# A change to a kernel

A Trainium2 kernel in Tile for eight cores. Each change is traced through the code before it is run; then its result is given, and at the end why.

## The inputs

From the reference program:

~~~python
kernel_name = 'mk_seq_preln_d1_jaxref_r8_46ca5b'
~~~

The reference program's inputs, by name, type and shape, before any split over the cores:

~~~text
L0_attn_x: bfloat16 [8, 512, 128]
L0_attn_Wk: bfloat16 [128, 128]
L0_attn_bk: bfloat16 [128]
L0_attn_Wv: bfloat16 [128, 512]
L0_attn_bv: bfloat16 [512]
L0_attn_Wf: bfloat16 [512, 128]
L0_attn_bf: bfloat16 [128]
L0_ffn_w_q: bfloat16 [128, 512]
L0_ffn_w_k: bfloat16 [128, 512]
L0_ffn_w_gate: bfloat16 [128, 64]
L0_ffn_value_experts: bfloat16 [8, 8, 128, 64]
L0_ffn_output_experts: bfloat16 [8, 8, 64, 128]
~~~

## The kernel

This version passes the check below.

~~~python
from concourse import mybir
F32 = mybir.dt.float32
BF = mybir.dt.bfloat16
HF = mybir.dt.float16
ALU = mybir.AluOpType
ACT = mybir.ActivationFunctionType
AX = mybir.AxisListType
def input_shard_spec():
    return {"L0_attn_x": (("core_a", "core_b", "hbm"), None, None)}
class Plan:
    HOP = 0.19
    def __init__(self, slots):
        self.busy = {e: [] for e in "ADG"}
        self.pe = 0.0
        self.work = {}
        self.slots = {k: [0.0] * n for k, n in slots.items()}
        self.ev = {}
        self.streams = []
    def when(self, *names):
        return max((self.ev.get(n, INF) for n in names), default=0.0)
    def peek(self, eng, cost, after):
        t = after
        for a, b in self.busy[eng]:
            if t + cost <= a:
                break
            t = max(t, b)
        return t
    def op(self, eng, cost, after):
        t = self.peek(eng, cost, after)
        self.busy[eng].append((t, t + cost))
        self.busy[eng].sort()
        return t + cost + self.HOP
    def chain(self, after, *ops):
        for eng, cost in ops:
            after = self.op(eng, cost, after)
        return after
    def rush(self, after, *ops):
        for eng, cost in ops:
            self.op(eng, cost, after)
            after += 0.25 + cost + self.HOP
        return after
    def best(self, after, lean=0.0, **cost):
        e = min(cost, key=lambda e: self.peek(e, cost[e], after) + cost[e] - (lean if e == "G" else 0.0))
        return e, self.op(e, cost[e], after)
    def take(self, tag):
        self.slots[tag].remove(min(self.slots[tag]))
    def give(self, tag, t):
        self.slots[tag].append(t)
    def add(self, prio, gen):
        self.streams.append([prio, gen, next(gen)])
    def start_of(self, req):
        t = max(req[0]() if callable(req[0]) else req[0], self.pe)
        need = {}
        for tag in req[2]:
            need[tag] = need.get(tag, 0) + 1
        for tag, n in need.items():
            have = sorted(self.slots[tag])
            t = max(t, have[n - 1] if len(have) >= n else INF)
        return t
    def run_pe(self, t, cost):
        while cost > 1e-9:
            w = int((t + 8.7) // 3.413)
            slow = 1.6 if w > 4 and self.work.get(w - 1, 0.0) < 1.57 else 1.0
            part = min(cost, ((w + 1) * 3.413 - 8.7 - t) / slow + 1e-6)
            self.work[w] = self.work.get(w, 0.0) + part
            t += part * slow
            cost -= part
        return t
    def run(self):
        while self.streams:
            at = [(self.start_of(x[2]), x[0]() if callable(x[0]) else x[0], i) for i, x in enumerate(self.streams)]
            first = min(at)[0]
            assert first < INF, "no stream can go on"
            t, _, i = min((a for a in at if a[0] <= first + 0.03), key=lambda a: a[1])
            x = self.streams[i]
            for tag in x[2][2]:
                self.take(tag)
            self.pe = self.run_pe(t, x[2][1])
            try:
                x[2] = x[1].send(self.pe + self.HOP)
            except StopIteration:
                del self.streams[i]
INF = float("inf")
PRIO = {
    "pre": [1.54, -0.45, -0.19, 3.24],
    "scores1": -0.98,
    "values1": 2.67,
    "post1": [0.62, 0.62, 0.62, 1.58],
    "qk2": [2.27, 1.9, 1.82, -0.69],
    "values2": [1.25, 2.25, 2.42, 2.13],
    "scores2": [2.86, 2.73, 1.92, 2.98],
    "attend2": [3.65, 2.71, 1.42, 3.01],
    "out2": [2.28, 1.19, 0.25, 3.14],
}
START = [0.0, 5, 5, 7.78]
GELU = {0: [0], 1: [1], 2: [2], 3: [3]}
RS_MIN, RS_MAX = 1e-30, 1e25
def kernel(tc, ins, outs):
    nc = tc.nc
    out = outs[0]
    x_d = ins["L0_attn_x"]
    NT = 4
    gdram = [nc.dram_tensor(f"gate_rows{t}", [64, 128], BF) for t in range(NT)]
    from contextlib import ExitStack
    with ExitStack() as es:
        cst = es.enter_context(tc.sbuf_pool(name="cst", bufs=1))
        per = es.enter_context(tc.sbuf_pool(name="per", bufs=1))
        gp = es.enter_context(tc.sbuf_pool(name="gp", bufs=3))
        g1p = es.enter_context(tc.sbuf_pool(name="g1p", bufs=1))
        wk = es.enter_context(tc.sbuf_pool(name="wk", bufs=2))
        pp = es.enter_context(tc.sbuf_pool(name="pp", bufs=8))
        p2p = es.enter_context(tc.sbuf_pool(name="p2p", bufs=10))
        yp = es.enter_context(tc.sbuf_pool(name="yp", bufs=3))
        ps_sc = es.enter_context(tc.psum_pool(name="ps_sc", bufs=2))
        ps_py = es.enter_context(tc.psum_pool(name="ps_py", bufs=3))
        ps_a1 = es.enter_context(tc.psum_pool(name="ps_a1", bufs=3))
        warm_in = cst.tile([128, 512], BF, name="warm_in")
        nc.gpsimd.memset(warm_in[:].bitcast(F32), 0.0)
        def warm(n):
            wt = ps_sc.tile([128, 512], F32, name="warm", tag="sc")
            for _ in range(n):
                nc.tensor.matmul(wt[:], warm_in[:, 0:128], warm_in[:], start=True, stop=True)
        xb = cst.tile([128, NT, 128], BF, name="xb")
        nc.sync.dma_start(out=xb[:, 0, :], in_=x_d[0, 0:128, :])
        nc.sync.dma_start(out=xb[:, 1:NT, :], in_=x_d[0, 128:512, :].rearrange("(t p) d -> p t d", p=128))
        Wk = cst.tile([128, 128], BF, name="Wk")
        nc.scalar.dma_start(out=Wk[:], in_=ins["L0_attn_Wk"][:, :])
        Wv = cst.tile([128, 512], BF, name="Wv")
        nc.sync.dma_start(out=Wv[:], in_=ins["L0_attn_Wv"][:, :])
        bias = cst.tile([128, 768], BF, name="bias")
        nc.gpsimd.memset(bias[:], 0.0)
        nc.scalar.dma_start(out=bias[0:1, 0:128], in_=ins["L0_attn_bk"][:].unsqueeze(0))
        nc.scalar.dma_start(out=bias[0:1, 128:640], in_=ins["L0_attn_bv"][:].unsqueeze(0))
        nc.scalar.dma_start(out=bias[0:1, 640:768], in_=ins["L0_attn_bf"][:].unsqueeze(0))
        e0 = cst.tile([128, 128], BF, name="e0")
        nc.vector.memset(e0[:], 0.0)
        nc.vector.memset(e0[0:1, :], 1.0)
        Wf = cst.tile([128, 4, 128], BF, name="Wf")
        Wf32 = cst.tile([128, 4, 128], F32, name="Wf32")
        Wg = cst.tile([128, 64], BF, name="Wg")
        nc.sync.dma_start(out=Wg[:], in_=ins["L0_ffn_w_gate"][:, :])
        nc.sync.dma_start(out=Wf[:], in_=ins["L0_attn_Wf"][:, :].rearrange("(c p) d -> p c d", p=128))
        Wq2 = cst.tile([128, 512], BF, name="Wq2")
        nc.sync.dma_start(out=Wq2[:], in_=ins["L0_ffn_w_q"][:, :])
        Wk2 = cst.tile([128, 512], BF, name="Wk2")
        nc.sync.dma_start(out=Wk2[:], in_=ins["L0_ffn_w_k"][:, :])
        VE = cst.tile([128, 8, 8, 64], BF, name="VE")
        for e in range(8):
            nc.sync.dma_start(out=VE[:, :, e, :], in_=ins["L0_ffn_value_experts"][e, :, :, :].rearrange("h d k -> d h k"))
        OE = cst.tile([128, 4, 8, 128], BF, name="OE")
        for h in range(8):
            nc.sync.dma_start(
                out=OE[64 * (h % 2) : 64 * (h % 2) + 64, h // 2, :, :],
                in_=ins["L0_ffn_output_experts"][:, h, :, :].rearrange("e k d -> k e d"),
            )
        ones_f = cst.tile([128, 128], F32, name="ones_f")
        nc.vector.memset(ones_f[:], 1.0)
        id_f = cst.tile([128, 128], F32, name="id_f")
        nc.gpsimd.affine_select(
            out=id_f[:], in_=ones_f[:], pattern=[[-1, 128]], compare_op=ALU.is_equal, fill=0.0, base=0, channel_multiplier=1
        )
        id_h = cst.tile([128, 128], HF, name="id_h")
        nc.vector.tensor_copy(id_h[:], id_f[:])
        id_b = cst.tile([128, 128], BF, name="id_b")
        nc.vector.tensor_copy(id_b[:], id_f[:])
        neg4 = cst.tile([128, 4, 128], BF, name="neg4")
        nc.vector.memset(neg4[:].rearrange("p a q -> p (a q)"), 0.0)
        nc.gpsimd.affine_select(
            out=neg4[:], in_=neg4[:], pattern=[[0, 4], [1, 128]], compare_op=ALU.is_ge, fill=-1e30, base=0, channel_multiplier=-1
        )
        mhalf = cst.tile([128, NT], F32, name="mhalf")
        nc.vector.memset(mhalf[:], -0.5)
        QM = [per.tile([128, 4, 4, 128], HF, name=f"QM{t}") for t in range(NT)]
        qM2 = [per.tile([128, 4, 2, 128], BF, name=f"qM2_{t}") for t in range(NT)]
        zero = cst.tile([128, 256], F32, name="zero")
        nc.vector.memset(zero[:], 0.0)
        nc.vector.memset(QM[0][:].rearrange("p s j q -> p (s j q)").bitcast(F32), 0.0)
        for t in (1, 3):
            nc.scalar.copy(
                QM[t][:].rearrange("p s j q -> p (s j q)").bitcast(F32).rearrange("p (a b) -> p a b", a=4),
                zero[:].unsqueeze(1).to_broadcast([128, 4, 256]),
            )
        KT = per.tile([128, NT, 4, 128], HF, name='KT')
        Qx = [per.tile([128, 16, 4, 8], HF, name=f"Qx{t}") for t in range(NT)]
        Kx = [per.tile([128, 16, 4, 8], HF, name=f"Kx{t}") for t in range(NT)]
        Vh = [per.tile([128, 16, 33], BF, name=f"Vh{t}") for t in range(NT)]
        Vl = [per.tile([128, 16, 32], BF, name=f"Vl{t}") for t in range(NT)]
        V2 = [per.tile([128, 8, 65], BF, name=f"V2_{t}") for t in range(NT)]
        def pads(t):
            nc.gpsimd.memset(Qx[t][:, :, 3, :], 0.0)
            nc.gpsimd.memset(Kx[t][:, :, 3, :], 0.0)
            nc.gpsimd.memset(Vh[t][:, :, 32:33], 1.0)
            nc.gpsimd.memset(V2[t][:, :, 64:65], 1.0)
        kT2 = [per.tile([128, 4, 128], BF, name=f"kT2_{t}") for t in range(NT)]
        x2T_ = [per.tile([128, 2, 128], HF, name=f"x2T{t}") for t in range(NT)]
        gm_ = [per.tile([128, 8, 8], BF, name=f"gm{t}") for t in range(NT)]
        gmB = [None] * NT
        xx1 = [per.tile([128, 128], F32, name=f"xx1_{t}") for t in range(NT)]
        xn = [per.tile([128, 128], F32, name=f"xn{t}") for t in range(NT)]
        own = [per.tile([128, 128], BF, name=f"own{t}") for t in range(NT)]
        every = [per.tile([128, 8, 128], BF, name=f"every{t}") for t in range(NT)]
        late = {}
        def rstd_of(var, n, tag):
            ve = wk.tile([128, n], F32, name=f"ve_{tag}", tag=f"ve_{tag}")
            nc.vector.tensor_scalar(ve[:], var, 1e-5, None, op0=ALU.add)
            r = wk.tile([128, n], F32, name=f"r_{tag}", tag=f"r_{tag}")
            late["r23"] = nc.gpsimd.tensor_tensor(r[:], ve[:], mhalf[:, 0:n], op=ALU.pow)
            return r
        o1 = per.tile([128, NT, 16, 32], F32, name="o1")
        o2 = [per.tile([128, 8, 64], BF, name=f"o2_{t}") for t in range(NT)]
        RS = per.tile([128, NT, 24], F32, name="RS")
        mv1 = per.tile([128, NT, 2], F32, name="mv1")
        SLOTS = {"sc": 2, "a1": 3, "py": 3, "p": 8, "p2": 10}
        pl = Plan(SLOTS)
        safe = False
        def queue():
            return nc.gpsimd if safe else nc.sync
        def copier(e):
            return {"A": nc.scalar.copy, "D": nc.vector.tensor_copy}[e]
        def mm(n):
            return max(n / 1.95, 25) / 1000 + 0.003
        def ln1(ts):
            for t in ts:
                st = wk.tile([128, 6], F32, name="st", tag="st")
                nc.vector.bn_stats(st[:], xb[:, t, :])
                nc.vector.bn_aggr(mv1[:, t, :], st[:])
            return rstd_of(mv1[:, ts[0] : ts[-1] + 1, 1], len(ts), f"ln1{ts[0]}")
        def prologue(t, r1, t0):
            yield t0, 0.0, []
            pads(t)
            x1 = wk.tile([128, 128], F32, name="x1", tag="x1")
            if t == 1:
                with tc.issue_after(late["kt", 0].ins):
                    nc.vector.tensor_scalar(x1[:], xb[:, t, :], mv1[:, t, 0:1], r1, op0=ALU.subtract, op1=ALU.mult)
            else:
                nc.vector.tensor_scalar(x1[:], xb[:, t, :], mv1[:, t, 0:1], r1, op0=ALU.subtract, op1=ALU.mult)
            qx = Qx[t][:]
            xs = wk.tile([128, 2, 128], HF, name="xs", tag="xs")
            nc.vector.tensor_copy(xs[:, 0, :], x1[:])
            nc.vector.tensor_tensor(xs[:, 1, :], x1[:], xs[:, 0, :], op=ALU.subtract)
            xhv = xs[:, 0, :].rearrange("p (h d) -> p h d", d=8)
            if t:
                pl.op("G", 0.38, t0 + 0.5)
            cp = nc.vector.tensor_copy if t == 0 else nc.gpsimd.tensor_copy
            cp(qx[:, :, 0:2, :], xhv.unsqueeze(2).to_broadcast([128, 16, 2, 8]))
            late["qx", t] = cp(qx[:, :, 2, :], xs[:, 1, :].rearrange("p (h d) -> p h d", d=8))
            nc.gpsimd.tensor_tensor(xx1[t][:], x1[:], xb[:, t, :], op=ALU.add)
            if t == 0:
                tc.no_sync_barrier()
            tx = pl.chain(t0, ("D", 0.6))
            tq = pl.chain(tx, ("D", 0.23) if t == 0 else ("G", 0.57))
            e = yield tx, 2 * mm(128), ["py"]
            pt = ps_py.tile([128, 2, 128], HF, name="pt", tag="py")
            nc.tensor.transpose(pt[:, 0, :], xs[:, 0, :], id_h[:])
            nc.tensor.transpose(pt[:, 1, :], xs[:, 1, :], id_h[:])
            x1T = wk.tile([128, 2, 128], HF, name="x1T", tag="x1T")
            who, tT = pl.best(e, A=0.264, D=0.2)
            copier(who)(x1T[:], pt[:])
            pl.give("py", tT)
            e = yield max(tq, 0), 4 * mm(128), ["py"]
            qs = qx.rearrange("p (s j) a d -> p s (j a d)", s=4)
            pq = ps_py.tile([128, 4, 128], HF, name="pq", tag="py")
            for s in range(4):
                nc.tensor.transpose(pq[:, s, :], qs[:, s, :], id_h[:])
            if t < 2:
                d = e
                for j in range(4):
                    who, tj = pl.best(e, A=0.478, D=0.331)
                    copier(who)(QM[t][32 * j : 32 * j + 32, :, j, :], pq[32 * j : 32 * j + 32, :, :])
                    d = max(d, tj)
                pl.give("py", d)
                pl.ev["QM", t] = d
            else:
                QT = wk.tile([128, 4, 128], HF, name="QT", tag="QT")
                who, d = pl.best(e, A=0.478, D=0.331)
                copier(who)(QT[:], pq[:])
                pl.give("py", d)
                for j in range(4):
                    nc.sync.dma_start(out=QM[t][32 * j : 32 * j + 32, :, j, :], in_=QT[32 * j : 32 * j + 32, :, :])
                pl.ev["QM", t] = d + 3.0
            e = yield tT, 3 * mm(128), ["py"]
            pk = ps_py.tile([128, 128], F32, name="pk", tag="py")
            nc.tensor.matmul(pk[:], x1T[:, 0, :], Wk[:], start=True, stop=False)
            nc.tensor.matmul(pk[:], x1T[:, 1, :], Wk[:], start=False, stop=False)
            nc.tensor.matmul(pk[:], e0[:], bias[:, 0:128], start=False, stop=True)
            kx = Kx[t][:]
            pkv = pk[:].rearrange("p (h d) -> p h d", d=8)
            nc.vector.tensor_copy(kx[:, :, 0:4:2, :], pkv.unsqueeze(2).to_broadcast([128, 16, 2, 8]))
            late["kx", t] = nc.vector.tensor_tensor(kx[:, :, 1, :], pkv, kx[:, :, 0, :], op=ALU.subtract)
            tk = pl.chain(e, ("D", 0.56))
            pl.give("py", tk)
            pl.ev["kx", t] = tk
            if t == 0:
                warm(5)
            e = yield tk, 4 * mm(128), ["py"]
            ks = kx.rearrange("p (s j) a d -> p s (j a d)", s=4)
            pk2 = ps_py.tile([128, 4, 128], HF, name="pk2", tag="py")
            for s in range(4):
                nc.tensor.transpose(pk2[:, s, :], ks[:, s, :], id_h[:])
            who, d = pl.best(e, A=0.478, D=0.331) if t else ("D", pl.op("D", 0.331, e))
            late["kt", t] = copier(who)(KT[:, t, :, :], pk2[:])
            pl.give("py", d)
            pl.ev["KT", t] = d
            e = yield tT, 3 * mm(512), ["py"]
            pv = ps_py.tile([128, 512], F32, name="pv", tag="py")
            nc.tensor.matmul(pv[:], x1T[:, 0, :], Wv[:], start=True, stop=False)
            nc.tensor.matmul(pv[:], x1T[:, 1, :], Wv[:], start=False, stop=False)
            nc.tensor.matmul(pv[:], e0[:], bias[:, 128:640], start=False, stop=True)
            pvv = pv[:].rearrange("p (h d) -> p h d", d=32)
            nc.scalar.copy(Vh[t][:, :, 0:32], pvv)
            nc.vector.tensor_tensor(Vl[t][:], pvv, Vh[t][:, :, 0:32], op=ALU.subtract)
            d = pl.chain(e, ("A", 0.478), ("D", 0.602))
            pl.give("py", d)
            pl.ev["V", t] = d
        units = []
        for t in range(NT):
            for u in range(2):
                for kb in [t] + list(range(t)):
                    for ss in range(2):
                        units.append((t, u, kb, ss))
        P = {}
        def scores1():
            for n, (t, u, kb, ss) in enumerate(units):
                e = yield (lambda t=t, kb=kb: pl.when(("QM", t), ("KT", kb))), mm(512) * (1 + (kb == t)), ["sc", "p"]
                s_ = 2 * u + ss
                sc = ps_sc.tile([128, 4, 128], F32, name="sc", tag="sc")
                nc.tensor.matmul(sc[:], KT[:, kb, s_, :], QM[t][:, s_, :, :], start=True, stop=kb != t)
                if kb == t:
                    nc.tensor.matmul(sc[:], id_b[:], neg4[:], start=False, stop=True)
                p = pp.tile([128, 4, 128], F32, name="p", tag="p")
                nc.scalar.activation(p[:], sc[:], ACT.Exp)
                x = pl.op("A", 0.478, e)
                pl.give("sc", x)
                hi = p[:].bitcast(BF).rearrange("p h (q two) -> p h q two", two=2)[:, :, :, 1]
                lo = pp.tile([128, 4, 128], BF, name="lo", tag="lo")
                who, d = pl.best(x, D=0.602, G=1.217, lean=0.5)
                (nc.gpsimd if who == "G" else nc.vector).tensor_tensor(lo[:], p[:], hi, op=ALU.subtract)
                P[n] = (hi, lo)
                pl.ev["lo", n] = d
        def values1():
            acc = None
            for n, (t, u, kb, ss) in enumerate(units):
                first = kb == t and ss == 0
                lastkb = kb == (t - 1 if t else 0)
                e = yield (lambda n=n, kb=kb: pl.when(("lo", n), ("V", kb))), 12 * 0.028, ["a1"] if first else []
                hi, lo = P.pop(n)
                if first:
                    acc = ps_a1.tile([128, 8, 33], F32, name="acc", tag="a1")
                for j in range(4):
                    h = 8 * u + 4 * ss + j
                    a = 4 * ss + j
                    nc.tensor.matmul(acc[:, a, :], hi[:, j, :], Vh[kb][:, h, :], start=first and j == 0, stop=False, skip_group_check=True)
                    nc.tensor.matmul(acc[:, a, 0:32], hi[:, j, :], Vl[kb][:, h, :], start=False, stop=False, skip_group_check=True)
                for j in range(4):
                    h = 8 * u + 4 * ss + j
                    a = 4 * ss + j
                    nc.tensor.matmul(acc[:, a, :], lo[:, j, :], Vh[kb][:, h, :], start=False, stop=lastkb, skip_group_check=True)
                pl.give("p", e)
                if lastkb and ss == 1:
                    rs = RS[:, t, 8 * u : 8 * u + 8]
                    nc.vector.reciprocal(rs, acc[:, :, 32])
                    nc.vector.tensor_tensor(
                        o1[:, t, 8 * u : 8 * u + 8, :], acc[:, :, 0:32], rs.unsqueeze(2).to_broadcast([128, 8, 32]), op=ALU.mult
                    )
                    d = pl.chain(e, ("D", 0.45))
                    pl.give("a1", d)
                    if u == 1:
                        pl.ev["o1", t] = d
                        if t in last_of:
                            start_post(last_of[t])
        last_of = GELU
        def start_post(ts):
            n = len(ts)
            g = g1p.tile([128, n, 4, 128], F32, name="g", tag=f"g{ts[0]}")
            nc.scalar.activation(
                g[:].rearrange("p t c n -> p (t c n)"), o1[:, ts[0] : ts[-1] + 1, :, :].rearrange("p t h d -> p (t h d)"), ACT.Gelu
            )
            d = pl.op("A", 1.283 + 0.5 * n + 1.283, pl.when(*[("o1", t) for t in ts])) - 1.283
            for i, t in enumerate(ts):
                pl.add(PRIO["post1"][t], post1(t, g[:, i, :, :], d))
        wf_ready = []
        def post1(t, g, t0):
            if not wf_ready:
                wf_ready.append(late.get(("qx", 3), late["qx", 1]))
                with tc.issue_after(wf_ready[0].ins):
                    nc.gpsimd.tensor_copy(Wf32[:], Wf[:])
            if not safe:
                with tc.issue_after(wf_ready[0].ins):
                    nc.gpsimd.memset(qM2[t][:].rearrange("p c j q -> p (c j q)").bitcast(F32), 0.0)
            e = yield t0, 4 * 0.135, ["py"]
            with tc.high_priority():
                pg = ps_py.tile([128, 4, 128], F32, name="pg", tag="py")
                for c in range(4):
                    nc.tensor.transpose(pg[:, c, :], g[:, c, :], id_f[:])
                gT = wk.tile([128, 4, 128], F32, name="gT", tag="gT")
                who, d = pl.best(e, A=0.478, D=0.598)
                copier(who)(gT[:], pg[:])
                pl.give("py", d)
            e = yield d, 1.0, ["py"]
            with tc.high_priority():
                pw = ps_py.tile([128, 128], F32, name="pw", tag="py")
                nc.tensor.matmul(pw[:], e0[:], bias[:, 640:768], start=True, stop=False)
                for c in range(4):
                    nc.tensor.matmul(pw[:], gT[:, c, :], Wf32[:, c, :], start=False, stop=c == 3)
                nc.vector.tensor_tensor(xn[t][:], pw[:], xx1[t][:], op=ALU.add)
                st = wk.tile([128, 6], F32, name="st2", tag="st")
                nc.vector.bn_stats(st[:], xn[t][:])
                mv = wk.tile([128, 2], F32, name="mv2", tag="mv2")
                nc.vector.bn_aggr(mv[:], st[:])
                r = rstd_of(mv[:, 1:2], 1, "ln2")
                x2 = wk.tile([128, 128], F32, name="x2", tag="x2")
                nc.vector.tensor_scalar(x2[:], xn[t][:], mv[:, 0:1], r[:], op0=ALU.subtract, op1=ALU.mult)
                x2s = wk.tile([128, 2, 128], HF, name="x2s", tag="x2s")
                nc.vector.tensor_copy(x2s[:, 0, :], x2[:])
                nc.vector.tensor_tensor(x2s[:, 1, :], x2[:], x2s[:, 0, :], op=ALU.subtract)
                pl.give("py", pl.op("D", 0.2, e))
                d = pl.rush(e, ("D", 0.75), ("G", 0.5), ("D", 0.7))
            e = yield d, 2 * mm(128), ["py"]
            with tc.high_priority():
                pt = ps_py.tile([128, 2, 128], HF, name="pt2", tag="py")
                nc.tensor.transpose(pt[:, 0, :], x2s[:, 0, :], id_h[:])
                nc.tensor.transpose(pt[:, 1, :], x2s[:, 1, :], id_h[:])
                x2T = x2T_[t]
                who, d = pl.best(e, A=0.264, D=0.2)
                copier(who)(x2T[:], pt[:])
                pl.give("py", d)
                pl.ev["x2T", t] = d
            e = yield d, 2 * mm(64), ["py"]
            with tc.high_priority():
                lg = ps_py.tile([128, 8, 8], F32, name="lg", tag="py")
                lgf = lg[:].rearrange("p h e -> p (h e)")
                nc.tensor.matmul(lgf, x2T[:, 0, :], Wg[:], start=True, stop=False)
                nc.tensor.matmul(lgf, x2T[:, 1, :], Wg[:], start=False, stop=True)
                lmax = wk.tile([128, 8], F32, name="lmax", tag="lmax")
                nc.vector.tensor_reduce(lmax[:], lg[:], axis=AX.X, op=ALU.max)
                th = wk.tile([128, 8], F32, name="th", tag="th")
                nc.scalar.activation(th[:], lmax[:], ACT.Tanh, scale=0.5)
                oh = wk.tile([128, 8, 8], F32, name="oh", tag="oh")
                nc.vector.tensor_tensor(oh[:], lg[:], lmax[:].unsqueeze(2).to_broadcast([128, 8, 8]), op=ALU.is_equal)
                gt = wk.tile([128, 8], F32, name="gt", tag="gt")
                nc.vector.tensor_scalar(gt[:], th[:], 0.5, 0.5, op0=ALU.mult, op1=ALU.add)
                gm = gm_[t]
                nc.vector.tensor_tensor(gm[:], oh[:], gt[:].unsqueeze(2).to_broadcast([128, 8, 8]), op=ALU.mult)
                d = pl.rush(e, ("D", 0.13))
                pl.give("py", d + 0.2)
                d = pl.rush(d, ("A", 0.1), ("D", 0.3))
                pl.ev["gm", t] = d
            e = yield d, mm(128), ["py"]
            with tc.high_priority():
                pgm = ps_py.tile([64, 128], BF, name="pgm", tag="py")
                nc.tensor.transpose(pgm[:], gm[:].rearrange("p h e -> p (h e)"), id_b[:])
                gmT = wk.tile([64, 128], BF, name="gmT", tag="gmT")
                nc.vector.tensor_copy(gmT[:], pgm[:])
                d = pl.op("D", 0.13, e)
                pl.give("py", d)
                queue().dma_start(out=gdram[t][:, :], in_=gmT[:])
                gmB[t] = gp.tile([128, 4, 8, 128], BF, name=f"gmB{t}", tag="gmB")
                for h2 in range(2):
                    src = gdram[t][:, :].rearrange("(hp two e) n -> two hp (e n)", two=2, e=8)[h2, :, :]
                    queue().dma_start(
                        out=gmB[t][64 * h2 : 64 * h2 + 64, :, :, :].rearrange("p hp e n -> p hp (e n)"), in_=src.partition_broadcast(64)
                    )
                pl.ev["gmB", t] = d + 8.5
        def prio(name):
            return lambda: PRIO[name][now.get(name, 0)]
        now = {}
        def qk2():
            for t in range(NT):
                now["qk2"] = t
                x2T = x2T_[t]
                for W in (Wq2, Wk2):
                    e = yield (lambda t=t: pl.when(("x2T", t))), 4 * mm(128), ["py"]
                    pq = ps_py.tile([128, 4, 128], F32, name="pq2", tag="py")
                    for c in range(4):
                        nc.tensor.matmul(pq[:, c, :], W[:, 128 * c : 128 * c + 128], x2T[:, 0, :], start=True, stop=True)
                    if W is Wk2:
                        who, d = pl.best(e, A=0.478, D=0.598)
                        copier(who)(kT2[t][:], pq[:])
                        pl.ev["k2", t] = d
                    else:
                        d = e
                        for j in range(2):
                            who, dj = pl.best(e, A=0.478, D=0.598)
                            copier(who)(qM2[t][64 * j : 64 * j + 64, :, j, :], pq[64 * j : 64 * j + 64, :, :])
                            d = max(d, dj)
                        pl.ev["q2", t] = d
                    pl.give("py", d)
        def values2():
            for t in range(NT):
                now["values2"] = t
                x2T = x2T_[t]
                def gmv(h, t=t):
                    return gm_[t][:, h, :].unsqueeze(1).to_broadcast([128, 64, 8])
                va = None
                G = [None, None]
                tG = [0.0, 0.0]
                vend = 0.0
                for step in ("Y0", "Y1", "Y2", "Y3", "Y4", "Y5", "V0", "Y6", "Y7", "V1"):
                    h = int(step[1])
                    if step[0] == "Y":
                        e = yield (lambda t=t: pl.when(("gm", t))), mm(512), ["py"]
                        if h % 4 == 0:
                            G[h // 4] = wk.tile([128, 4, 64, 8], BF, name="G", tag="G")
                        py = ps_py.tile([128, 64, 8], F32, name="py", tag="py")
                        nc.tensor.matmul(py[:], x2T[:, 0, :], VE[:, h, :, :].rearrange("p e k -> p k e"), start=True, stop=True)
                        Gh = G[h // 4][:, h % 4, :, :]
                        direct = pl.peek("D", 0.602, e) + 0.602
                        ta = pl.peek("A", 0.478, e) + 0.478 + pl.HOP
                        via = min(pl.peek("D", 0.335, ta) + 0.335, pl.peek("G", 1.05, ta) + 1.05)
                        if direct <= via - 0.5:
                            nc.vector.tensor_tensor(Gh, py[:], gmv(h), op=ALU.mult)
                            d = pl.op("D", 0.602, e)
                            pl.give("py", d)
                        else:
                            Y = yp.tile([128, 64, 8], BF, name="Y", tag="Y")
                            nc.scalar.copy(Y[:], py[:])
                            d = pl.op("A", 0.478, e)
                            pl.give("py", d)
                            who, d = pl.best(d, D=0.335, G=1.05, lean=0.4)
                            (nc.gpsimd if who == "G" else nc.vector).tensor_tensor(Gh, Y[:], gmv(h), op=ALU.mult)
                        tG[h // 4] = max(tG[h // 4], d)
                    else:
                        e = yield tG[h], 8 * mm(256), ["a1"] if h == 0 else []
                        if h == 0:
                            va = ps_a1.tile([128, 8, 64], F32, name="va", tag="a1")
                        for x in range(8):
                            nc.tensor.matmul(
                                va[:, 4 * h : 4 * h + 4, :], id_b[:], G[h][:, :, :, x], start=h == 0 and x == 0, stop=x == 7, skip_group_check=True
                            )
                        if h == 1:
                            who, d = pl.best(e, A=0.478, D=0.598)
                            copier(who)(V2[t][:, :, 0:64], va[:])
                            pl.give("a1", d)
                            pl.ev["V2", t] = d
        units2 = [(t, u, kb) for t in range(NT) for u in range(2) for kb in range(t + 1)]
        P2 = {}
        def scores2():
            for n, (t, u, kb) in enumerate(units2):
                now["scores2"] = t
                e = yield (lambda t=t, kb=kb: pl.when(("q2", t), ("k2", kb))), 2 * mm(256), ["sc", "p2"]
                sc = ps_sc.tile([128, 4, 128], F32, name="sc2", tag="sc")
                for c_ in range(2):
                    c = 2 * u + c_
                    nc.tensor.matmul(sc[:, 2 * c_ : 2 * c_ + 2, :], kT2[kb][:, c, :], qM2[t][:, c, :, :], start=c_ == 0, stop=True, skip_group_check=True)
                p = p2p.tile([128, 4, 128], BF, name="p2", tag="p2")
                nc.scalar.activation(p[:], sc[:], ACT.Exp, scale=0.125)
                d = pl.op("A", 0.478, e)
                pl.give("sc", d)
                if kb == t:
                    nc.gpsimd.affine_select(
                        out=p[:], in_=p[:], pattern=[[0, 4], [1, 128]], compare_op=ALU.is_ge, fill=0.0, base=0, channel_multiplier=-1
                    )
                    d = pl.op("G", 0.58, d)
                P2[n] = p
                pl.ev["p2", n] = d
        def attend2():
            acc = None
            for n, (t, u, kb) in enumerate(units2):
                now["attend2"] = t
                e = yield (lambda n=n, kb=kb, t=t: pl.when(("p2", n), ("V2", kb), ("V2", t) if kb == 0 else ("p2", n))), 4 * 0.036, ["a1"] if kb == 0 else []
                p = P2.pop(n)
                if kb == 0:
                    acc = ps_a1.tile([128, 4, 65], F32, name="acc2", tag="a1")
                for c in range(4):
                    nc.tensor.matmul(
                        acc[:, c, :], p[:, c, :], V2[kb][:, 4 * u + c, :], start=kb == 0 and c == 0, stop=kb == t, skip_group_check=True
                    )
                pl.give("p2", e)
                if kb == t:
                    rs = RS[:, t, 16 + 4 * u : 20 + 4 * u]
                    nc.vector.reciprocal(rs, acc[:, :, 64])
                    nc.vector.tensor_tensor(
                        o2[t][:, 4 * u : 4 * u + 4, :], acc[:, :, 0:64], rs.unsqueeze(2).to_broadcast([128, 4, 64]), op=ALU.mult
                    )
                    d = pl.chain(e, ("D", 0.43))
                    pl.give("a1", d)
                    pl.ev["o2", t, u] = d
        def out2():
            for t in range(NT):
                now["out2"] = t
                e = yield (lambda t=t: max(pl.when(("o2", t, 0), ("o2", t, 1), ("gmB", t)), pl.ev["out", t - 3] + 8.5 if t >= 3 else 0.0)), 4 * mm(128), ["py", "a1"]
                po = ps_py.tile([128, 4, 128], BF, name="po", tag="py")
                for hp in range(4):
                    nc.tensor.transpose(po[:, hp, :], o2[t][:, 2 * hp : 2 * hp + 2, :].rearrange("p a k -> p (a k)"), id_b[:])
                if t == NT - 1 and not safe:
                    warm(1)
                pf = ps_a1.tile([128, 128], F32, name="pf", tag="a1")
                for hp in range(4):
                    og = yp.tile([128, 8, 128], BF, name="og", tag="og")
                    nc.vector.tensor_tensor(og[:], po[:, hp, :].unsqueeze(1).to_broadcast([128, 8, 128]), gmB[t][:, hp, :, :], op=ALU.mult)
                    d = pl.op("D", 0.602, e)
                    if hp == 3:
                        pl.give("py", d)
                    e2 = yield d, 8 * mm(128), []
                    for x in range(8):
                        nc.tensor.matmul(pf[:], og[:, x, :], OE[:, hp, x, :], start=hp == 0 and x == 0, stop=hp == 3 and x == 7)
                nc.vector.tensor_tensor(own[t][:], pf[:], xn[t][:], op=ALU.add)
                pl.give("a1", pl.op("D", 0.2, e2))
                pl.ev["out", t] = e2
                if not safe:
                    send(t)
        def send(t):
            with tc.collective(replica_groups=[list(range(8))], shared_outs=[every[t][:]], sems=1) as cc:
                (recv,) = cc.sems
                cc.remote_dma_broadcast_einops(every[t][:], own[t][:], remote_sem=recv, repeat="R p f -> S p R f")
                cc.wait_inc(recv, 16, acquire=[every[t][:]])
            queue().dma_start(out=out[:, 128 * t : 128 * t + 128, :].rearrange("r p d -> p r d"), in_=every[t][:])
        ones_b = cst.tile([128, 128], BF, name="ones_b")
        nc.gpsimd.memset(ones_b[:], 1.0)
        nc.gpsimd.memset(QM[2][:].rearrange("p s j q -> p (s j q)").bitcast(F32), 0.0)
        flag = per.tile([128, 2], BF, name="flag")
        flags = per.tile([128, 8, 2], BF, name="flags")
        bad_i = per.tile([1, 1], mybir.dt.int32, name="bad_i")
        def guard():
            e = yield (lambda: pl.when(("o2", NT - 1, 0), ("o2", NT - 1, 1))), 0.0, []
            allr = RS[:].rearrange("p t c -> p (t c)")
            c1 = wk.tile([128, 24 * NT], F32, name="c1", tag="c1")
            nc.vector.tensor_scalar(c1[:], allr, RS_MIN, None, op0=ALU.is_ge)
            c2 = wk.tile([128, 24 * NT], F32, name="c2", tag="c2")
            nc.vector.scalar_tensor_tensor(c2[:], allr, RS_MAX, c1[:], op0=ALU.is_le, op1=ALU.mult)
            okp = wk.tile([128, 1], BF, name="okp", tag="okp")
            nc.vector.tensor_reduce(okp[:], c2[:], axis=AX.X, op=ALU.min)
            e = yield pl.chain(e, ("D", 0.4)), 0.05, ["py"]
            cnt = ps_py.tile([128, 1], F32, name="cnt", tag="py")
            nc.tensor.matmul(cnt[:], ones_b[:], okp[:], start=True, stop=True)
            nc.vector.tensor_scalar(flag[:], cnt[:].to_broadcast([128, 2]), 127.5, None, op0=ALU.is_lt)
            pl.give("py", pl.op("D", 0.1, e))
            with tc.collective(replica_groups=[list(range(8))], shared_outs=[flags[:]], sems=1) as cc:
                (recv,) = cc.sems
                cc.remote_dma_broadcast_einops(flags[:], flag[:], remote_sem=recv, repeat="R p f -> S p R f")
                cc.wait_inc(recv, 16, acquire=[flags[:]])
        def row_softmax(srow, w, scale, prob, rs):
            m = wk.tile([128, 1], F32, name="m", tag="m")
            nc.vector.tensor_reduce(m[:], srow, axis=AX.X, op=ALU.max)
            nc.vector.tensor_scalar(m[:], m[:], -scale, None, op0=ALU.mult)
            l = wk.tile([128, 1], F32, name="l", tag="l")
            nc.scalar.activation(prob, srow, ACT.Exp, scale=scale, bias=m[:], accum_out=l[:])
            nc.vector.reciprocal(rs[:], l[:])
        def safe1():
            for t in range(NT):
                w = 128 * (t + 1)
                for h in range(16):
                    s_, j = h // 4, h % 4
                    yield 0.0, 1.0, []
                    sc = ps_sc.tile([128, 512], F32, name="sc", tag="sc")
                    nc.tensor.matmul(
                        sc[:, 0:w].rearrange("p (t k) -> p t k", k=128), QM[t][:, s_, j, :], KT[:, 0 : t + 1, s_, :], start=True, stop=False
                    )
                    nc.tensor.matmul(sc[:, w - 128 : w], neg4[:, 0, :], id_b[:], start=False, stop=True)
                    p = pp.tile([128, 512], F32, name="p", tag="p")
                    rs = wk.tile([128, 1], F32, name="rs", tag="rs")
                    row_softmax(sc[:, 0:w], w, 1.0, p[:, 0:w], rs)
                    pt = ps_py.tile([128, NT, 128], F32, name="ptf", tag="py")
                    for kb in range(t + 1):
                        nc.tensor.transpose(pt[:, kb, :], p[:, 128 * kb : 128 * kb + 128], id_f[:])
                    pT = pp.tile([128, NT, 128], F32, name="pTf", tag="p")
                    nc.vector.tensor_copy(pT[:, 0 : t + 1, :], pt[:, 0 : t + 1, :])
                    hi = pT[:].bitcast(BF).rearrange("p h (q two) -> p h q two", two=2)[:, :, :, 1]
                    lo = pp.tile([128, NT, 128], BF, name="lo", tag="lo")
                    nc.vector.tensor_tensor(lo[:, 0 : t + 1, :], pT[:, 0 : t + 1, :], hi[:, 0 : t + 1, :], op=ALU.subtract)
                    acc = ps_a1.tile([128, 32], F32, name="acc", tag="a1")
                    for kb in range(t + 1):
                        nc.tensor.matmul(acc[:], hi[:, kb, :], Vh[kb][:, h, 0:32], start=kb == 0, stop=False)
                        nc.tensor.matmul(acc[:], hi[:, kb, :], Vl[kb][:, h, :], start=False, stop=False)
                        nc.tensor.matmul(acc[:], lo[:, kb, :], Vh[kb][:, h, 0:32], start=False, stop=kb == t)
                    nc.vector.tensor_scalar(o1[:, t, h, :], acc[:], rs[:], None, op0=ALU.mult)
                pl.ev["o1", t] = 0.0
                if t in last_of:
                    start_post(last_of[t])
        def safe2():
            for t in range(NT):
                w = 128 * (t + 1)
                for h in range(8):
                    c, j = h // 2, h % 2
                    yield (lambda t=t: pl.when(("q2", t), ("k2", t), ("V2", t))), 1.0, []
                    sc = ps_sc.tile([128, 512], F32, name="sc2", tag="sc")
                    for kb in range(t + 1):
                        nc.tensor.matmul(sc[:, 128 * kb : 128 * kb + 128], qM2[t][:, c, j, :], kT2[kb][:, c, :], start=kb == 0, stop=False)
                    nc.tensor.matmul(sc[:, w - 128 : w], neg4[:, 0, :], id_b[:], start=False, stop=True)
                    p = p2p.tile([128, 512], BF, name="p2", tag="p2")
                    rs = wk.tile([128, 1], F32, name="rs", tag="rs")
                    row_softmax(sc[:, 0:w], w, 0.125, p[:, 0:w], rs)
                    pt = ps_py.tile([128, NT, 128], BF, name="ptb", tag="py")
                    for kb in range(t + 1):
                        nc.tensor.transpose(pt[:, kb, :], p[:, 128 * kb : 128 * kb + 128], id_b[:])
                    pT = p2p.tile([128, NT, 128], BF, name="pTb", tag="p2")
                    nc.vector.tensor_copy(pT[:, 0 : t + 1, :], pt[:, 0 : t + 1, :])
                    acc = ps_a1.tile([128, 64], F32, name="acc2", tag="a1")
                    for kb in range(t + 1):
                        nc.tensor.matmul(acc[:], pT[:, kb, :], V2[kb][:, h, 0:64], start=kb == 0, stop=kb == t)
                    nc.vector.tensor_scalar(o2[t][:, h, :], acc[:], rs[:], None, op0=ALU.mult)
                    if h % 4 == 3:
                        pl.ev["o2", t, h // 4] = 0.0
        def pre(t, t0):
            yield (lambda: max(t0, pl.when(("kx", 0)) - 0.2)), 0.0, []
            yield (lambda: pl.when(("KT", 0)) - 0.4), 0.0, []
            if t not in late:
                if t == 1:
                    r = ln1([1])
                else:
                    with tc.issue_after(late["kt", 0].ins):
                        r = ln1([2, 3])
                    d = pl.chain(t0, ("D", 0.62), ("G", 0.66))
                    pl.op("G", 0.55 + 4 * 0.45, d)
                    pl.op("A", 1.9, t0 - 2.0)
                for i in [1] if t == 1 else [2, 3]:
                    late[i] = r[:, i - 2 : i - 1] if i > 1 else r
            yield from prologue(t, late[t], t0 + 1.0)
        with tc.manual_schedule(engines={mybir.EngineType.PE}):
            warm(10)
            ra = ln1([0])
            pl.add(-2, prologue(0, ra[:, 0:1], 3.2))
            for t in (1, 2, 3):
                pl.add(PRIO["pre"][t], pre(t, START[t]))
            pl.add(PRIO["scores1"], scores1())
            pl.add(PRIO["values1"], values1())
            for i, stream in enumerate((qk2, values2, scores2, attend2, out2)):
                pl.add(prio(stream.__name__), stream())
            pl.add(-1, guard())
            pl.run()
        worst = wk.tile([1, 1], F32, name="worst", tag="worst")
        nc.vector.tensor_reduce(worst[:], flags[0:1, :, :].rearrange("p r f -> p (r f)"), axis=AX.X, op=ALU.max)
        nc.vector.tensor_copy(bad_i[:], worst[:])
        safe = True
        tc.no_sync_barrier()
        bad = nc.values_load(bad_i[0:1, 0:1], min_val=0, max_val=1)
        with tc.If(bad != 0, preferred_fallthrough_block=False):
            pl = Plan(SLOTS)
            pl.ev.update({("QM", t): 0.0 for t in range(NT)})
            with tc.manual_schedule(engines={mybir.EngineType.PE}):
                pl.add(1, safe1())
                pl.add(2, safe2())
                pl.add(3, out2())
                pl.add(2.4, qk2())
                pl.add(2.5, values2())
                pl.run()
            for t in range(NT):
                send(t)
~~~

## The check

Each version is built for the chip and then run in the instruction-level simulator with its race detector on. The run must end, and the outputs must be finite and agree with the reference within bounds. A version can fail by a data race, a semaphore race, a deadlock, NaN or inf, wrong values, a read of memory that it has not written, or a refusal by the build. The simulator fills memory that was never written with NaN and refuses most reads of bytes that still belong to an earlier tile. Tile gives a tile its slot at its first write; tiles of one tag take their slots in the order in which the code first writes them, while other ready work may be reordered; a deadlock over slots is found when the kernel is built.

## Change 1, to the kernel above

~~~diff
--- before.py
+++ after.py
@@ -82,17 +82,17 @@
                 del self.streams[i]
 INF = float("inf")
 PRIO = {
-    "pre": [1.54, -0.45, -0.19, 3.24],
-    "scores1": -0.98,
-    "values1": 2.67,
-    "post1": [0.62, 0.62, 0.62, 1.58],
-    "qk2": [2.27, 1.9, 1.82, -0.69],
-    "values2": [1.25, 2.25, 2.42, 2.13],
-    "scores2": [2.86, 2.73, 1.92, 2.98],
-    "attend2": [3.65, 2.71, 1.42, 3.01],
-    "out2": [2.28, 1.19, 0.25, 3.14],
+    "pre": [2.6, -1, 2.6, 2.6],
+    "scores1": 0.03,
+    "values1": 3.08,
+    "post1": [1.57, -0.3, 1.06, -0.34],
+    "qk2": [-0.97, 2.25, 1.08, -0.15],
+    "values2": [-0.12, 3.07, 2.05, 0.12],
+    "scores2": [2.15, 2.15, 2.15, 1.27],
+    "attend2": [0.26, -0.46, 1.1, 0.18],
+    "out2": [1.94, 1.94, 1.94, 1.94],
 }
-START = [0.0, 5, 5, 7.78]
+START = [0, 5.6, 8.5, 10.47]
 GELU = {0: [0], 1: [1], 2: [2], 3: [3]}
 RS_MIN, RS_MAX = 1e-30, 1e25
 def kernel(tc, ins, outs):
~~~

### Trace

**Step 1, the diff.**
- `PRIO`: every number changes. These are the tie-break keys `run()` uses to choose the next PE stream. No tile, tag, shape, bank or semaphore is edited, but the emission order of the streams moves, and with it the PE order (`manual_schedule` on PE) and the first-write order inside each tag.
- `START`: prologues 1 to 3 go from 5, 5, 7.78 to 5.6, 8.5, 10.47. This also alters only emission order.

**Step 2, START and lookups made while the code is emitted.** Could `late["kt", 0]` or `late["qx", 1]` be read before it is set?
- `pre` yields on `pl.when(("KT", 0)) - 0.4`, and `start_of` gives INF until prologue 0 emits the `KT` copy. So `late["kt", 0]` exists.
- By hand, prologue 0 starts at 3.2. Its `tx` is 3.99, `tk` about 6.29, and `KT` of 0 about 7.27. `pre` 1 therefore resumes near 6.87 with key -1.
- Its prologue body sets `late["qx", 1]` near 7, while the first scores wait for 7.27. The first `post1` comes after four score units and their values, so `late.get(("qx", 3), late["qx", 1])` finds its default.

**Step 3, data order in the main plan.** Can a new key emit a reader ahead of its writer?
- `scores1` waits for `QM` and `KT`, `values1` for `lo` and `V`, and `qk2` for `x2T`.
- `values2` waits for `gm`, `scores2` for `q2` and `k2`, and `attend2` for `p2` and `V2`. `out2` waits for both `o2` halves and `gmB`.
- Each event is set after its writer is emitted and is INF before that, so no key can overtake it. `guard` waits for `o2` of t=3, by which time all of `RS` is written.

**Step 4, PSUM slots in the main plan.**
- `py`: every holder gives its slot in the step that took it, except `out2`, which needs nothing further from another stream.
- `a1`: three slots, with at most one each for `values1`, `values2` and `attend2`. Each holder goes on through `sc`, `p`, `p2` or `py`, which are given back in order. `out2` takes `py` and `a1` together.
- The uncounted `warm` tiles in `sc` have no later reader. No cycle appears here.

**Step 5, two-slot SBUF tags in the main plan.**
- `x1T` of t=3 needs a slot that pv of t=1 has left. Prologue 1 has key -1 and ends well before prologue 3 begins at 11.47.
- `gT` and `x2s` would need three `post1` streams in one short stage with the youngest overtaking. The `o1` results are spaced by 8, 12 and 16 units, so this is not expected.

**Step 6, the fallback branch uses the same keys.** The code under `tc.If(bad != 0, ...)` is also built. There `safe1` is added with key 1, and it calls `start_post`, which does `pl.add(PRIO["post1"][t], ...)`. `PRIO["post1"]` is now `[1.57, -0.3, 1.06, -0.34]`, where it was `[0.62, 0.62, 0.62, 1.58]`. Does `post1` still run in the order of t?
- `safe1` yields `0.0, 1.0, []`, so its start is always `self.pe` and it is always among the earliest.
- t=0: sixteen steps, PE time about 16. `post1(0)` is added with a request time near 2, so its start is also `pe`. Key 1.57 loses to key 1, at this step and at every later step of `safe1`.
- t=1: at about 32, `post1(1)` is added with key -0.3 and wins whenever it is ready. Its stages need delays of at most some 3 µs, and sixteen or more `safe1` steps follow. It completes and writes `gmB[1]`, the first of the branch.
- t=2: `post1(2)` has key 1.06, which also loses to 1. It waits.
- t=3: `post1(3)` is added and `safe1` ends. `post1` 0, 2 and 3 are now all ready at the same `pe`.

**Step 7, the end of that plan.** Could `post1(0)` still catch up? Times count from the end of `safe1`.
- pg: t=3 goes first (-0.34), then t=2 (1.06) at 0.54, then t=0 at 1.08.
- pw: t=3 at 1.62, t=2 at 2.62, t=0 at 3.62.
- The `rush` delay is 3.27 after e for each, so the transposes come at about 6.08, 7.08 and 8.08.
- pgm: about 8.97 for t=3, then t=2, then t=0.
- `qk2`, `values2`, `safe2` and `out2` all begin with t=0. They wait for `x2T` or `gm` of t=0, so none of them slips ahead to free anything.

The emission order of `gmB` in the branch is therefore 1, 3, 2, 0. With the old keys `post1` 0, 1 and 2 beat `safe1` in turn, and the order was 0, 1, 2, 3.

**Step 8, three slots for four tiles.** `gp` has `bufs=3`, and the tiles share `tag="gmB"`.
- First writes in code order: `gmB[1]`, `gmB[3]` and `gmB[2]` take the three slots. `gmB[0]` needs one released.
- The readers of those tiles are the `og` products in `out2`, whose loop is `for t in range(NT)`. For t=0 it reads `gmB[0]`, and the `pf` matmuls for t=0 wait for that.
- The products for t=1 read `po` of t=1, whose transposes stand after the t=0 `pf` matmuls in the manual PE order. So `gmB[1]` cannot be released before `out2(0)` is done.
- `out2(0)` waits for the DMA into `gmB[0]`, which waits for a slot held by t=1, 2 or 3. The cycle closes.
- The plan does not see it: `SLOTS` has no entry for `gmB`, and `pl.ev["gmB", t]` is set at emission.

**Step 9, remaining places in the branch.** `gT` and `x2s` go in order 3, 2, 0 for both writes and PE reads, so two slots serve. In the main plan `post1(0)` starts several µs before the others and `gmB[0]` is not last, so the same cycle is not expected there.

**Step 10, weighing.** The data order holds on every path. The fallback branch puts `gmB[0]` fourth in a three-slot tag whose readers run from t=0, and the planner fixes this order whatever the run's data. The forecast is a deadlock over slots, found when the kernel is built.

Verdict before the run: it deadlocks (chance of passing: 4 in 100).

### Result

The version deadlocked.

~~~text
concourse.bass_interp.DeadlockException: Deadlock detected!
Tile gmB0_4215 (needed by I-4216, InstDMACopy from kernel.py::460) is waiting for a slot of tag 'gmB' of pool 'gp' (bufs=3); all of that tag's slots are held by gmB1_3278, gmB2_4194, gmB3_4161.
If the tiles on a line above must be live at the same time, raise bufs= for their tag or give some of them another tag.
Core 0, ins I-4483, InstTensorTensor from kernel.py::590 deadlocked waiting for instruction I-4216, InstDMACopy from kernel.py::460 to complete in instruction I-4483
Core 0, ins I-4483, InstTensorTensor from kernel.py::590 deadlocked waiting for instruction I-4217, InstDMACopy from kernel.py::460 to complete in instruction I-4483
Core 0, ins I-4503, InstMatmult from kernel.py::596 deadlocked waiting for instruction I-4483, InstTensorTensor from kernel.py::590 to complete in instruction I-4503
Core 0, ins I-4504, InstMatmult from kernel.py::596 deadlocked waiting for instruction I-4483, InstTensorTensor from kernel.py::590 to complete in instruction I-4504
Core 0, ins I-4504, InstMatmult from kernel.py::596 deadlocked waiting for instruction I-4503, InstMatmult from kernel.py::596 to start in instruction I-4504
Core 0, ins I-4505, InstMatmult from kernel.py::596 deadlocked waiting for instruction I-4504, InstMatmult from kernel.py::596 to start in instruction I-4505
Core 0, ins I-4507, InstMatmult from kernel.py::596 deadlocked waiting for instr
~~~

## Trying a fix

Steps 6 to 8 found this: `gmB0_4215` waits in `gp` (bufs=3) while `gmB1_3278`, `gmB3_4161` and `gmB2_4194` hold it; `og` product I-4483 waits for its DMA I-4216. The message is cut. `safe1` needs a key above every new `post1` key, which keeps those keys and adds no SBUF.

~~~diff
--- before.py
+++ after.py
@@ -729,5 +729,5 @@
             pl.ev.update({("QM", t): 0.0 for t in range(NT)})
             with tc.manual_schedule(engines={mybir.EngineType.PE}):
-                pl.add(1, safe1())
+                pl.add(1.8, safe1())
                 pl.add(2, safe2())
                 pl.add(3, out2())
~~~

With 1.8 above 1.57, each of `post1` 0, 1 and 2 beats `safe1` and ends within the sixteen steps of the next t, so `gmB` is first written in the order 0, 1, 2, 3. `gmB[3]` then waits only for `out2(0)`. Since 1.8 stays below 2, 2.4, 2.5 and 3, the other branch streams keep their places. No buffer is added. The remaining risk is a fault of the new main order that this deadlock hid; steps 3 to 5 show none. Chance of passing: 89 in 100.

The patched version passed the check.

The run confirms that `pl.add(1.8, safe1())` removes the slot cycle and that no fault of the main order stood behind it for this check; the patched version was not run on a chip. The patch cures the fault. It gives up the branch order in which `safe1` went ahead of `post1` 0 and 2, and every new `PRIO` value stays. `SLOTS` still has no `gmB` entry, so the planner still cannot see a cycle over the slots of that tag.

## Why change 1 failed

Where four tiles share three slots, the first tile that the readers need must be among the first three written. The message and the code together give this rule: `out2` reads from t=0, and the fixed PE order keeps later readers behind it.

Before the change the `post1` key 0.62 of t=0, 1 and 2 beat the 1 of `safe1`, so the branch wrote `gmB` in the order 0, 1, 2, 3. The planner itself protected nothing. The message does not name the branch as the site, but the passing run of a patch that touches only the branch shows it.

On a chip. The build stops while the instructions are being ordered, so no program exists and nothing reaches a chip.

The trace in hindsight. The forecast was right, for the right cause. Steps 6 to 8 decided it.

Three statements are false. Step 1 says `START` "also alters only emission order". Planned times also feed `best` and the `direct` test in `values2`, so they choose the engine or route of copies and products too. Step 2 has `pre` 1 resume near 6.87, but the `pv` matmuls of prologue 0 hold the planned PE from about 6.56 to 7.36, so it resumes there; key -1 still puts it ahead of the first scores. Step 5 has prologue 1 end well before 11.47, but replayed by hand its `tk` falls near 12.45, and its `pk2` and `pv` come after that. The verdict did not rest on any of the three.

Step 7's times recount: 3.27 for `rush`, 8.97 for the first pgm.

Steps 5 and 9 on the main plan were estimates when written. The patch leaves that plan as it was, and the patched version passed, so no slot cycle lies there. The pass does not prove the planned times.

To carry over. When planner priorities change, replay them in every plan that uses them, the fallback branch included. Compare the resulting first-write order of any tag that has fewer slots than tiles with the order in which its readers run.
